# A change to a kernel

A Trainium2 kernel in raw Bass. Each change is traced through the code before it is run; then its result is given, and at the end why.

## The inputs

From the reference program:

~~~python
kernel_name = 'mk_adj_preln_d1_adj_r2_ff9b28'
_drawn_inputs = setup_inputs
def setup_inputs(seed: int=0):
    np.random.seed(seed)
    _w = jnp.asarray
    def _rec_inputs():
        import jax
        import jax.numpy as jnp
        _gk = jax.random.key(seed)
        x = -0.0005963 + 1.001 * jax.random.normal(jax.random.fold_in(_gk, 1), (2048, 256), jnp.float32)
        _w = (1.0 + jnp.arange(2048, dtype=jnp.float32)) ** (-0.5)
        _w = _w / _w.mean()
        _pij = jnp.clip(0.0078125 * _w[:, None] * _w[None, :], 0.0, 1.0)
        _a = jax.random.uniform(jax.random.fold_in(_gk, 2), (2048, 2048)) < _pij
        _af = _a.astype(jnp.float32)
        adj = _af
        return (x, adj)
    x, adj = _rec_inputs()
    def _L0_gnn_setup():
        import jax, jax.numpy as jnp
        import numpy as np
        N = 3072
        D_IN = 256
        D_OUT = 256
        DENSITY = 0.005
        key = jax.random.key(seed)
        ks = jax.random.split(key, 12)
        x = jax.random.normal(ks[0], (N, D_IN), dtype=jnp.float32)
        adj_a = (jax.random.uniform(ks[1], (N, N)) < DENSITY).astype(jnp.float32)
        adj_b = (jax.random.uniform(ks[2], (N, N)) < DENSITY).astype(jnp.float32)
        W_sa = jax.random.normal(ks[3], (D_IN, D_OUT), dtype=jnp.float32) * (1.414 / np.sqrt(D_IN + D_OUT))
        a_sa = jax.random.normal(ks[4], (1, 2 * D_OUT), dtype=jnp.float32) * (1.414 / np.sqrt(1 + 2 * D_OUT))
        stdv = 1.0 / np.sqrt(D_OUT)
        W_gcnb = jax.random.uniform(ks[5], (D_IN, D_OUT), minval=-stdv, maxval=stdv, dtype=jnp.float32)
        b_gcnb = jax.random.uniform(ks[6], (D_OUT,), minval=-stdv, maxval=stdv, dtype=jnp.float32)
        s = 1.0 / np.sqrt(2 * D_IN)
        Wa = jax.random.uniform(ks[7], (1, 2 * D_IN), minval=-s, maxval=s, dtype=jnp.float32)
        ba = jax.random.uniform(ks[8], (1,), minval=-s, maxval=s, dtype=jnp.float32)
        Wb = jax.random.uniform(ks[9], (1, 2 * D_IN), minval=-s, maxval=s, dtype=jnp.float32)
        bb = jax.random.uniform(ks[10], (1,), minval=-s, maxval=s, dtype=jnp.float32)
        return {'x': x, 'adj_a': adj_a, 'adj_b': adj_b, 'W_sa': W_sa, 'a_sa': a_sa, 'W_gcnb': W_gcnb, 'b_gcnb': b_gcnb, 'Wa': Wa, 'ba': ba, 'Wb': Wb, 'bb': bb}
    _L0_gnn_all = _L0_gnn_setup()
    _L0_gnn_in = {k: v for k, v in _L0_gnn_all.items() if k in ('W_sa', 'a_sa', 'W_gcnb', 'b_gcnb', 'Wa', 'ba', 'Wb', 'bb')}
    del _L0_gnn_all
    return {'x': x, 'adj': adj, 'L0_gnn_W_sa': _L0_gnn_in['W_sa'], 'L0_gnn_a_sa': _L0_gnn_in['a_sa'], 'L0_gnn_W_gcnb': _L0_gnn_in['W_gcnb'], 'L0_gnn_b_gcnb': _L0_gnn_in['b_gcnb'], 'L0_gnn_Wa': _L0_gnn_in['Wa'], 'L0_gnn_ba': _L0_gnn_in['ba'], 'L0_gnn_Wb': _L0_gnn_in['Wb'], 'L0_gnn_bb': _L0_gnn_in['bb']}
def setup_inputs(seed=0):
    import zlib
    import numpy as np
    out = dict(_drawn_inputs(seed))
    spreads = {}
    factors = {'L0_gnn_W_sa': 2.942, 'L0_gnn_a_sa': 8.0, 'L0_gnn_b_gcnb': 23.426, 'L0_gnn_Wa': 4.262}
    for name, (base, spread) in spreads.items():
        noise = np.random.default_rng([zlib.crc32(name.encode()), seed]).standard_normal(out[name].shape)
        drawn = base * np.exp(spread * noise) if base else spread * noise
        out[name] = jnp.asarray(drawn.astype(out[name].dtype))
    for name, factor in factors.items():
        out[name] = (out[name] * factor).astype(out[name].dtype)
    return out
~~~

## The kernel

This version passes the check below. Parts that the changes do not touch are left out, as marked.

~~~python
from contextlib import ExitStack
import math
import concourse.bass as bass
from concourse import mybir
F32 = mybir.dt.float32
F16 = mybir.dt.float16
ALU = mybir.AluOpType
ACT = mybir.ActivationFunctionType
P = 128
N = 2048
D = 256
NT = N // P
KT = D // P
GT = 4
NG = NT // GT
CW = 512
NC = N // CW
NPAIR = NT // 2
JP = NT // 2
NE = NC * JP
ZRING = 3
LAG = 2
ESLOT = 12
ADJ = 3
AGG = 3
BANK = 512
H_SCALE = 2.0 ** 8
W_SCALE = 2.0 ** 5
PROD = H_SCALE * W_SCALE
MV_SCALE = 2.0 ** 4
E_SCALE = 2.0 ** 15
FAR = 60000.0
LN_EPS = 1e-5
SUM_EPS = 1e-5
SLOPE = 0.01
CA, CB, SL, SR = range(4)
NX = 4
WA = D + NX
WG = D + 2
C_AVEC, C_WT = 0, 4
C_END = C_WT + KT * D
R_BAB, R_BIAS = 0, 2
R_END = R_BIAS + D
WARM = 7
UNITS = ((0, 1), (1, 2), (2, 4), (4, 6), (6, 8), (8, 10), (10, 12), (12, 14), (14, 16))
NU = len(UNITS)
SL_PARTS = ((0, 4), (4, 16))
SL_UNIT = 4
SL_BANKS = (2, 0)
SL_COLS = slice(BANK - P, BANK)
X_PARTS = ((0, 1), (1, 2), (2, 4), (4, 6), (6, 8), (8, 12), (12, 16))
WIDE_BANKS = (6, 2)
B_BANKS = (4, 6, 4, 4)
ADJ_PIECES = ((0, 0, 2), (0, 2, 4), (0, 4, 8), (0, 8, 12), (0, 12, 16), (1, 0, 8), (1, 8, 16), (2, 0, 8), (2, 8, 16), (3, 0, 8), (3, 8, 16))
def x_part(u):
    return next(i for i, (lo, hi) in enumerate(X_PARTS) if lo <= UNITS[u][0] < hi)
def piece_of(c, j):
    return next(i for i, (pc, lo, hi) in enumerate(ADJ_PIECES) if pc == c and lo <= j < hi)
def build(nc, x, adj_t, w_wide, w_post, consts, rows, sl_line, out):
    with ExitStack() as ctx:
        def sb(name, shape, dt):
            return ctx.enter_context(nc.sbuf_tensor(name, shape, dt))
        def sem(name):
            return ctx.enter_context(nc.semaphore(name))
        ps = ctx.enter_context(nc.psum_tensor("ps", [P, 8, BANK], F32))
        wa_sb = sb("wa_sb", [P, KT, WG], F32)
        wg_sb = sb("wg_sb", [P, KT, WG], F32)
        c_sb = sb("c_sb", [P, C_END], F32)
# ... lines 69 to 73 left out
        ident = sb("ident", [P, P], F32)
# ... lines 75 to 78 left out
        x_sb = sb("x_sb", [P, NT, D], F32)
# ... lines 80 to 85 left out
        nat_hi = sb("nat_hi", [P, NT, D], F16)
        nat_lo = sb("nat_lo", [P, NT, D], F16)
        mv_hi = sb("mv_hi", [P, NT, D + 2], F16)
        mv_lo = sb("mv_lo", [P, NT, D + 2], F16)
        exs = sb("exs", [P, NT, NX], F32)
        factor_l = sb("factor_l", [P, NT], F32)
        scale_a = sb("scale_a", [P, NT], F32)
        column = sb("column", [P, NT], F32)
        eps_col = sb("eps_col", [P, NT], F32)
        gate_c = sb("gate_c", [P, NT, 2], F32)
        sl_row = sb("sl_row", [P, N], F32)
        adj16 = sb("adj16", [P, ADJ, NT, CW], F16)
        e_hi = sb("e_hi", [P, 2 * ESLOT, CW], F16)
        e_lo = sb("e_lo", [P, 2 * ESLOT, CW], F16)
        h0t_hi = e_hi[:, 16:24, :].rearrange("p (k s) n -> p k (s n)", k=KT)
        h0t_lo = e_lo[:, 16:24, :].rearrange("p (k s) n -> p k (s n)", k=KT)
        zeros = e_hi[:, 0, :]
        z = sb("z", [P, ZRING, 2, CW], F32)
        far = sb("far", [P, 2, 2, CW], F16)
        agg_hi = sb("agg_hi", [P, AGG, KT, CW], F16)
        agg_lo = sb("agg_lo", [P, AGG, KT, CW], F16)
        gate_in = sb("gate_in", [P, 2, 2, 2], F32)
        gate_t = sb("gate_t", [P, 2, 2, 2], F32)
        gate_b = sb("gate_b", [P, 2, 2], F32)
        den = sb("den", [P, 2, 2], F32)
        rden = sb("rden", [P, 2, 2], F32)
        weight_a = sb("weight_a", [P, 2, 2], F32)
        part_b = sb("part_b", [P, 2, D], F32)
        sl_turn = [part_b[0:hi - lo, h, 0:P] for h, (lo, hi) in enumerate(SL_PARTS)]
        gated_b = sb("gated_b", [P, 2, 2, D], F32)
        logit = sb("logit", [P, 2, 2, D], F32)
        res = sb("res", [P, 2, 2, D], F32)
        x_landed = [sem(f"x_landed{i}") for i in range(len(X_PARTS))]
        x_back = [sem(f"x_back{g}") for g in range(NG)]
        wa_landed = sem("wa_landed")
        wg_landed = sem("wg_landed")
        rows_landed = sem("rows_landed")
        adj_landed = [sem(f"adj_landed{i}") for i in range(len(ADJ_PIECES))]
# ... lines 124 to 137 left out
        var_ready = sem("var_ready")
        rstd_ready = sem("rstd_ready")
        norm_ready = sem("norm_ready")
        h0_done = sem("h0_done")
        nat_high = sem("nat_high")
        nat_ready = sem("nat_ready")
        turned = sem("turned")
        h0t_high = sem("h0t_high")
        h0t_ready = sem("h0t_ready")
        wide_product = sem("wide_product")
        exs_ready = sem("exs_ready")
        factors_done = sem("factors_done")
        scales_ready = sem("scales_ready")
        mv_high = sem("mv_high")
        mv_ready = sem("mv_ready")
        column_done = sem("column_done")
        column_high = sem("column_high")
        narrow_ready = sem("narrow_ready")
        sl_turned = sem("sl_turned")
        sl_moved = sem("sl_moved")
        sl_stored = [sem(f"sl_stored{h}") for h in range(2)]
        sl_ready = [sem(f"sl_ready{h}") for h in range(2)]
        xh_ready = sem("xh_ready")
        b_done = sem("b_done")
# ... lines 162 to 179 left out
        a_read = sem("a_read")
        tanh_done = sem("tanh_done")
        res_ready = sem("res_ready")
        wt_sb = c_sb[:, C_WT:C_END].rearrange("p (k d) -> p k d", k=KT)
        wl_bank = ps[:, 7, 0:2 * KT].rearrange("p (k n) -> p k n", k=KT)
        last_halves = (slice(D // 2, D), slice(0, D // 2))
        last_banks = (3, 1)
        def turn_bank(u):
            n = (UNITS[u][1] - UNITS[u][0]) * P
            return ps[:, u % 2, 0:KT * n].rearrange("p (k n) -> p k n", k=KT)
        def h0t_cols(tile, u):
            return tile[:, :, UNITS[u][0] * P:UNITS[u][1] * P]
        def wide_bank(t):
            return WIDE_BANKS[t // 2 % 2] + t % 2
        block = ctx.enter_context(nc.Block())
        @block.sync
        def _(sp):
            def load_x(i):
                lo, hi = X_PARTS[i]
                sp.dma_start(x_sb[:, lo:hi, :], x[:, lo:hi, :]).then_inc(x_landed[i], 16)
            load_x(0)
            load_x(1)
            load_x(2)
            sp.dma_start(wa_sb[:, :, :], w_wide).then_inc(wa_landed, 16)
            sp.dma_start(c_sb[:, :], consts).then_inc(c_landed, 16)
            load_x(3)
            sp.wait_ge(x_landed[2], 16)
            load_x(4)
            sp.wait_ge(x_landed[3], 16)
            load_x(5)
            sp.wait_ge(x_landed[4], 16)
            load_x(6)
            sp.wait_ge(x_landed[6], 16)
            sp.dma_start(wg_sb[:, :, :], w_post).then_inc(wg_landed, 16)
            sp.dma_start(r_sb[:, :], rows).then_inc(rows_landed, 16)
            def sl_store(h):
                lo, hi = SL_PARTS[h]
                sp.wait_ge(sl_moved, h + 1)
                sp.dma_start(sl_line[lo * P:hi * P].rearrange("(t i) -> t i", i=P), sl_turn[h]).then_inc(sl_stored[h], 16)
            def sl_spread(h):
                sp.wait_ge(sl_stored[h], 16)
                part = slice(SL_PARTS[h][0] * P, SL_PARTS[h][1] * P)
                sp.dma_start(sl_row[:, part], sl_line[part].partition_broadcast(P)).then_inc(sl_ready[h], 16)
            sl_store(0)
            sl_spread(0)
            sl_store(1)
            sp.wait_ge(turned, NU)
            sp.wait_ge(nat_ready, NPAIR)
            for g in range(NG):
                ts = slice(g * GT, (g + 1) * GT)
                sp.dma_start(x_sb[:, ts, :], x[:, ts, :]).then_inc(x_back[g], 16)
            sl_spread(1)
            for p in range(NPAIR - 1):
                sp.wait_ge(res_ready, p + 1)
                sp.dma_start(out[:, 2 * p:2 * p + 2, :], res[:, p % 2, :, :]).then_inc(res_free[p % 2], 16)
            sp.wait_ge(res_ready, NPAIR)
            sp.dma_start(out[:, NT - 2, :], res[:, 1, 0, :]).then_inc(res_free[1], 16)
            for k, cols in enumerate(last_halves):
                sp.wait_ge(res_ready, NPAIR + 1 + k)
                sp.dma_start(out[:, NT - 1, cols], res[:, 1, 1, cols]).then_inc(res_free[1], 16)
            sp.wait_ge(res_free[0], 16 * (NPAIR // 2))
            sp.wait_ge(res_free[1], 16 * (NPAIR // 2 + 2))
        @block.gpsimd
        def _(pool):
            def load_adj(i):
                c, lo, hi = ADJ_PIECES[i]
                pool.dma_start(adj16[:, c % ADJ, lo:hi, :], adj_t[c, :, lo:hi, :]).then_inc(adj_landed[i], 16)
            def norms(u):
                ts = slice(*UNITS[u])
                pool.wait_ge(var_ready, u + 1)
                pool.tensor_tensor(rstd[:, ts], var_s[:, ts], power[:, 0:UNITS[u][1] - UNITS[u][0]], ALU.pow).then_inc(rstd_ready, 1)
                pool.wait_ge(rstd_ready, u + 1)
                pool.tensor_tensor(shift[:, ts], neg_mean[:, ts], rstd[:, ts], ALU.mult).then_inc(norm_ready, 1)
            pool.memset(power[:, :], -0.5).then_inc(ident_ready, 1)
            pool.memset(ident[:, :], 0.0).then_inc(ident_ready, 1)
            pool.wait_ge(ident_ready, 2)
            pool.affine_select(out=ident[:, :], in_=ident[:, :], compare_op=ALU.not_equal, fill=1.0,
                               base=0, pattern=[[-1, P]], channel_multiplier=1).then_inc(ident_ready, 1)
            pool.wait_ge(x_landed[0], 16)
            load_adj(0)
            norms(0)
            norms(1)
            load_adj(1)
            norms(2)
            load_adj(2)
            norms(3)
            load_adj(3)
            norms(4)
            load_adj(4)
            norms(5)
            norms(6)
            load_adj(5)
            norms(7)
            norms(8)
            load_adj(6)
            load_adj(7)
            load_adj(8)
            pool.wait_ge(scales_ready, NPAIR)
            pool.tensor_scalar(column[:, :], scale_a[:, :], PROD, None, ALU.mult).then_inc(column_done, 1)
            pool.wait_ge(column_done, 1)
            pool.tensor_copy(mv_hi[:, :, D], column[:, :]).then_inc(column_high, 1)
            pool.wait_ge(column_high, 1)
            pool.tensor_tensor(mv_lo[:, :, D], column[:, :], mv_hi[:, :, D], ALU.subtract).then_inc(narrow_ready, 1)
            pool.wait_ge(factors_done, 1)
            pool.tensor_scalar(eps_col[:, :], factor_l[:, :], SUM_EPS * E_SCALE * MV_SCALE, None, ALU.mult)
            pool.wait_ge(rows_landed, 16)
            for m in range(2):
                ins = pool.tensor_scalar(gate_c[:, :, m], exs[:, :, CA + m], r_sb[:, R_BAB + m:R_BAB + m + 1], None, ALU.add)
            ins.then_inc(narrow_ready, 1)
            pool.wait_ge(b_done, 1)
            pool.wait_ge(far_ready, JP)
            load_adj(9)
            load_adj(10)
        @block.scalar
        def _(act):
            def h0_tiles(u):
                act.wait_ge(norm_ready, u + 1)
                for t in range(*UNITS[u]):
                    act.activation(x_sb[:, t, :], x_sb[:, t, :], ACT.Relu, bias=shift[:, t:t + 1],
                                   scale=rstd[:, t:t + 1]).then_inc(h0_done, 1)
            def h0t_highs(u):
                act.wait_ge(turned, u + 1)
                act.activation(h0t_cols(h0t_hi, u), turn_bank(u), ACT.Copy).then_inc(h0t_high, 1)
            def nat_highs(p):
                ts = slice(2 * p, 2 * p + 2)
                act.wait_ge(h0_done, 2 * p + 2)
                act.activation(nat_hi[:, ts, :], x_sb[:, ts, :], ACT.Copy).then_inc(nat_high, 1)
            def mv_highs(p):
                act.wait_ge(exs_ready, p + 1)
                if p == SL_UNIT - 1:
                    sl_lines(0)
                act.activation(scale_a[:, 2 * p:2 * p + 2], exs[:, 2 * p:2 * p + 2, SR], ACT.Exp, bias=log_s[:, 0:1],
                               scale=-SLOPE).then_inc(scales_ready, 1)
                act.wait_ge(scales_ready, p + 1)
                for t in range(2 * p, 2 * p + 2):
                    act.activation(mv_hi[:, t, 0:D], ps[:, wide_bank(t), 0:D], ACT.Copy,
                                   scale=scale_a[:, t:t + 1]).then_inc(mv_high, 1)
            def sl_lines(h):
                act.wait_ge(sl_turned, h + 1)
                act.activation(sl_turn[h], ps[0:SL_PARTS[h][1] - SL_PARTS[h][0], SL_BANKS[h], SL_COLS], ACT.Copy).then_inc(sl_moved, 1)
            def agg_highs(c):
                act.wait_ge(b_done, c + 1)
                if c >= AGG:
                    act.wait_ge(post_product, 2 * (c - AGG) + 2)
                bank = B_BANKS[c]
                act.activation(agg_hi[:, c % AGG, :, :], ps[:, bank:bank + 2, :], ACT.Copy, scale=1.0 / H_SCALE)\
                    .then_inc(agg_high, 1)
            def act_exp(n):
                act.wait_ge(z_done, n + 1)
                act.activation(z[:, n % ZRING, :, :], z[:, n % ZRING, :, :], ACT.Exp, bias=log_e[:, 0:1],
                               scale=SLOPE - 1.0).then_inc(exp_done, 1)
            def act_high(n):
                if n >= ESLOT:
                    act.wait_ge(e_used, n - ESLOT + 1)
                elif n == 8:
                    act.wait_ge(wide_product, NT)
                act.wait_ge(exp_done, n + 1)
                s = 2 * (n % ESLOT)
                act.activation(e_hi[:, s:s + 2, :], z[:, n % ZRING, :, :], ACT.Copy).then_inc(e_high, 1)
            def half_added(g):
                xs = x_sb[:, g * GT:(g + 1) * GT, :]
                act.wait_ge(x_back[g], 16)
                act.activation(xs, xs, ACT.Copy, bias=0.5).then_inc(xh_ready, 1)
            def gates(p):
                act.wait_ge(gate_arg, p + 1)
                if p >= 2:
                    act.wait_ge(weight_done, p - 1)
                act.activation(gate_t[:, p % 2, :, :], gate_in[:, p % 2, :, :], ACT.Tanh, scale=0.5).then_inc(gate_tanh, 1)
            def gated(p):
                act.wait_ge(b_read, p + 1)
                act.wait_ge(gate_b_done, p + 1)
                if p >= 2:
                    act.wait_ge(a_read, p - 1)
                for q in range(2):
                    ins = act.activation(gated_b[:, p % 2, q, :], part_b[:, q, :], ACT.Copy, scale=gate_b[:, p % 2, q:q + 1])
                ins.then_inc(b_gated, 1)
            def squashed(p, n, q=slice(0, 2), cols=slice(0, D)):
                act.wait_ge(a_read, n + 1)
                act.activation(logit[:, p % 2, q, cols], logit[:, p % 2, q, cols], ACT.Tanh, scale=0.25).then_inc(tanh_done, 1)
            act.wait_ge(consts_ready, 1)
            act.activation(table[:, :], log_e[:, :], ACT.Exp)
# ... lines 361 to 363 left out
            h0t_highs(1)
            h0_tiles(2)
            nat_highs(0)
            nat_highs(1)
            h0t_highs(2)
            mv_highs(0)
            h0_tiles(3)
            nat_highs(2)
            for p in range(1, NPAIR):
                if p + 1 < NPAIR:
                    h0t_highs(p + 2)
                if p + 2 < NPAIR:
                    h0_tiles(p + 3)
                    nat_highs(p + 2)
                mv_highs(p)
            act.activation(factor_l[:, :], exs[:, :, SL], ACT.Exp, scale=SLOPE).then_inc(factors_done, 1)
            agg_highs(0)
            sl_lines(1)
            act.wait_ge(wg_landed, 16)
            act.activation(wg_hi[:, :, :], wg_sb[:, :, :], ACT.Copy, scale=W_SCALE).then_inc(wg_high, 1)
            for n in range(NE):
                act_exp(n)
                if n >= 1:
                    act_high(n - 1)
                if n in (2, 3, 4):
                    half_added(n - 2)
                if n == 6:
                    agg_highs(1)
                    half_added(3)
                if n == 10:
                    agg_highs(2)
                    gates(0)
                if n == 11:
                    gated(0)
                if n == 13:
                    gates(1)
                if n == 14:
                    gated(1)
# ... lines 402 to 430 left out
        def _(dve):
# ... lines 432 to 434 left out
            def moments(u):
                lo, hi = UNITS[u]
                dve.wait_ge(x_landed[x_part(u)], 16)
                for t in range(lo, hi):
                    dve.bn_stats(stats[:, t, :], x_sb[:, t, :]).then_inc(stats_done, 1)
                for t in range(lo, hi):
                    dve.wait_ge(stats_done, t + 1)
                    dve.bn_aggr(mean_var[:, t, :], stats[:, t, :]).then_inc(moments_done, 1)
                dve.wait_ge(moments_done, hi)
                dve.tensor_scalar(neg_mean[:, lo:hi], mean_var[:, lo:hi, 0], -1.0, None, ALU.mult)
                dve.tensor_scalar(var_s[:, lo:hi], mean_var[:, lo:hi, 1], LN_EPS, H_SCALE ** -2, ALU.add, ALU.mult)\
                    .then_inc(var_ready, 1)
            def w_wide():
                dve.wait_ge(wa_landed, 16)
                dve.tensor_scalar(wa_hi[:, :, 0:WG], wa_sb[:, :, :], W_SCALE, None, ALU.mult).then_inc(wa_high, 1)
                dve.wait_ge(wa_high, 1)
                dve.scalar_tensor_tensor(out=wa_lo[:, :, 0:WG], in0=wa_sb[:, :, :], scalar=W_SCALE, in1=wa_hi[:, :, 0:WG],
                                         op0=ALU.mult, op1=ALU.subtract).then_inc(wa_low, 1)
            def w_scores():
                dve.wait_ge(wl_product, 1)
                dve.tensor_scalar(wa_hi[:, :, WG:WA], wl_bank, W_SCALE, None, ALU.mult).then_inc(wl_high, 1)
                dve.wait_ge(wl_high, 1)
                dve.scalar_tensor_tensor(out=wa_lo[:, :, WG:WA], in0=wl_bank, scalar=W_SCALE, in1=wa_hi[:, :, WG:WA],
                                         op0=ALU.mult, op1=ALU.subtract).then_inc(wa_ready, 1)
            def w_post_low():
                dve.wait_ge(wg_high, 1)
                dve.scalar_tensor_tensor(out=wg_lo[:, :, :], in0=wg_sb[:, :, :], scalar=W_SCALE, in1=wg_hi[:, :, :],
                                         op0=ALU.mult, op1=ALU.subtract).then_inc(wg_ready, 1)
            def h0t_lows(u):
                dve.wait_ge(h0t_high, u + 1)
                dve.tensor_tensor(h0t_cols(h0t_lo, u), turn_bank(u), h0t_cols(h0t_hi, u), ALU.subtract).then_inc(h0t_ready, 1)
            def nat_lows(p):
                ts = slice(2 * p, 2 * p + 2)
                dve.wait_ge(nat_high, p + 1)
                dve.tensor_tensor(nat_lo[:, ts, :], x_sb[:, ts, :], nat_hi[:, ts, :], ALU.subtract).then_inc(nat_ready, 1)
            def narrow_results(p):
                bank = wide_bank(2 * p)
                dve.wait_ge(wide_product, 2 * p + 2)
                dve.tensor_scalar(exs[:, 2 * p:2 * p + 2, :], ps[:, bank:bank + 2, D:D + NX], 1.0 / PROD, None, ALU.mult)\
                    .then_inc(exs_ready, 1)
            def mv_lows(p):
                for t in range(2 * p, 2 * p + 2):
                    dve.wait_ge(mv_high, t + 1)
                    dve.scalar_tensor_tensor(out=mv_lo[:, t, 0:D], in0=ps[:, wide_bank(t), 0:D],
                                             scalar=scale_a[:, t:t + 1], in1=mv_hi[:, t, 0:D],
                                             op0=ALU.mult, op1=ALU.subtract).then_inc(mv_ready, 1)
            def agg_lows(c):
                dve.wait_ge(agg_high, c + 1)
                bank = B_BANKS[c]
                dve.scalar_tensor_tensor(out=agg_lo[:, c % AGG, :, :], in0=ps[:, bank:bank + 2, :], scalar=1.0 / H_SCALE,
                                         in1=agg_hi[:, c % AGG, :, :], op0=ALU.mult, op1=ALU.subtract).then_inc(agg_ready, 1)
            def dve_far(n):
                c, j = n // JP, 2 * (n % JP)
                dve.wait_ge(adj_landed[piece_of(c, j)], 16)
                if n >= 2:
                    dve.wait_ge(z_done, n - 1)
                dve.tensor_scalar(far[:, n % 2, :, :], adj16[:, c % ADJ, j:j + 2, :], -FAR, FAR, ALU.mult, ALU.add)\
                    .then_inc(far_ready, 1)
            def dve_z(n):
                c, j = n // JP, 2 * (n % JP)
                if j == 0:
                    dve.wait_ge(sl_ready[min(c, 1)], 16)
                if n >= ZRING:
                    dve.wait_ge(e_ready, n - ZRING + 1)
                dve.wait_ge(far_ready, n + 1)
                for u in range(2):
                    ins = dve.scalar_tensor_tensor(out=z[:, n % ZRING, u, :], in0=sl_row[:, c * CW:(c + 1) * CW],
                                                   scalar=exs[:, j + u, SR:SR + 1], in1=far[:, n % 2, u, :],
                                                   op0=ALU.add, op1=ALU.max)
                ins.then_inc(z_done, 1)
            def dve_low(n):
                dve.wait_ge(e_high, n + 1)
                s = 2 * (n % ESLOT)
                dve.tensor_tensor(e_lo[:, s:s + 2, :], z[:, n % ZRING, :, :], e_hi[:, s:s + 2, :], ALU.subtract)\
                    .then_inc(e_ready, 1)
            def b_parts(p):
# ... lines 511 to 522 left out
            def b_gates(p):
                dve.wait_ge(gate_tanh, p + 1)
                if p >= 2:
                    dve.wait_ge(b_gated, p - 1)
                dve.tensor_scalar(gate_b[:, p % 2, :], gate_t[:, p % 2, :, 1], 1.0, None, ALU.add).then_inc(gate_b_done, 1)
            def a_weights(p, n, done, q=slice(0, 2)):
                s = p % 2
                ts = slice(2 * p + q.start, 2 * p + q.stop)
                banks = slice(2 * s + q.start, 2 * s + q.stop)
                dve.wait_ge(a_done, done)
                dve.tensor_tensor(den[:, s, q], ps[:, banks, D], eps_col[:, ts], ALU.add).then_inc(den_done, 1)
                dve.wait_ge(den_done, n + 1)
                dve.reciprocal(rden[:, s, q], den[:, s, q]).then_inc(rden_done, 1)
                dve.wait_ge(rden_done, n + 1)
                dve.scalar_tensor_tensor(out=weight_a[:, s, q], in0=gate_t[:, s, q, 0], scalar=1.0, in1=rden[:, s, q],
                                         op0=ALU.add, op1=ALU.mult).then_inc(weight_done, 1)
            def logits(p, n, q=range(2)):
                s = p % 2
                dve.wait_ge(weight_done, n + 1)
                dve.wait_ge(b_gated, p + 1)
                if p >= 2:
                    dve.wait_ge(res_ready, p - 1)
                for qq in q:
                    ins = dve.scalar_tensor_tensor(out=logit[:, s, qq, :], in0=ps[:, 2 * s + qq, 0:D],
                                                   scalar=weight_a[:, s, qq:qq + 1], in1=gated_b[:, s, qq, :],
                                                   op0=ALU.mult, op1=ALU.add)
                ins.then_inc(a_read, 1)
            def results(p, n, q=slice(0, 2), cols=slice(0, D)):
                s = p % 2
                dve.wait_ge(tanh_done, n + 1)
                if p >= 2:
                    dve.wait_ge(res_free[s], 16 * (p // 2))
                if p == 0:
                    dve.wait_ge(xh_ready, NG)
                ts = slice(2 * p + q.start, 2 * p + q.stop)
                dve.scalar_tensor_tensor(out=res[:, s, q, cols], in0=logit[:, s, q, cols], scalar=0.5, in1=x_sb[:, ts, cols],
                                         op0=ALU.mult, op1=ALU.add).then_inc(res_ready, 1)
            def a_side(p):
                a_weights(p, p, p + 1)
                logits(p, p)
# ... lines 563 to 570 left out
            moments(3)
            narrow_results(0)
            nat_lows(1)
            h0t_lows(2)
            moments(4)
            mv_lows(0)
            for p in range(1, NPAIR):
                if p + 1 < NPAIR:
                    nat_lows(p + 1)
                if p > 1:
                    mv_lows(p - 1)
                if p + 4 < NU:
                    moments(p + 4)
                narrow_results(p)
                if p + 1 < NPAIR:
                    h0t_lows(p + 2)
            mv_lows(NPAIR - 1)
            agg_lows(0)
            w_post_low()
            dve_far(0)
            for n in range(NE):
                if n + 1 < NE:
                    dve_far(n + 1)
                dve_z(n)
                if n >= LAG:
                    dve_low(n - LAG)
                if n == 7:
                    agg_lows(1)
                if n == 10:
                    b_parts(0)
                    agg_lows(2)
                if n == 11:
                    b_gates(0)
                if n == 13:
                    a_side(0)
                    b_parts(1)
# ... lines 607 to 653 left out
        def _(pe):
            three = [(k, a, b) for k in range(KT) for a, b in ((0, 0), (0, 1), (1, 0))]
            h0t = (h0t_hi, h0t_lo)
            wa2 = (wa_hi, wa_lo)
            wg2 = (wg_hi, wg_lo)
            nat = (nat_hi, nat_lo)
            agg = (agg_hi, agg_lo)
            def turn(u):
                if u >= 2:
                    pe.wait_ge(h0t_ready, u - 1)
                for t in range(*UNITS[u]):
                    pe.wait_ge(h0_done, t + 1)
                    for k in range(KT):
                        cols = slice((t - UNITS[u][0]) * P, (t - UNITS[u][0] + 1) * P)
                        ins = pe.transpose(turn_bank(u)[:, k, cols], x_sb[:, t, k * P:(k + 1) * P], ident[:, :])
                ins.then_inc(turned, 1)
            def wide_part(t, cols):
                for i, (k, a, b) in enumerate(three):
                    ins = pe.matmul(ps[:, wide_bank(t), cols], h0t[a][:, k, t * P:(t + 1) * P],
                                    wa2[b][:, k, cols], start=(i == 0), stop=(i == len(three) - 1))
                return ins
            def wide(u):
                pe.wait_ge(h0t_ready, u + 1)
                if u == 1:
                    pe.wait_ge(wa_ready, 1)
                for t in range(*UNITS[u]):
                    if t >= 4:
                        pe.wait_ge(mv_ready, t - 3)
                    if t == UNITS[SL_UNIT][0]:
                        sl_lines(0)
                    wide_part(t, slice(0, WA)).then_inc(wide_product, 1)
            def sl_lines(h):
                lo, hi = SL_PARTS[h]
                pe.wait_ge(exs_ready, hi // 2)
                pe.transpose(ps[0:hi - lo, SL_BANKS[h], SL_COLS], exs[:, lo:hi, SL], ident[:, :]).then_inc(sl_turned, 1)
            def b_half(c, j, h):
                for k in range(KT):
                    ins = pe.matmul(ps[:, B_BANKS[c] + k, :], nat[h][:, j, k * P:(k + 1) * P],
                                    adj16[:, c % ADJ, j, :], start=(j == 0 and h == 0), stop=(j == NT - 1 and h == 1))
                if j == NT - 1 and h == 1:
                    ins.then_inc(b_done, 1)
            def b_pair(p):
                for h in range(2):
                    pe.wait_ge((nat_high, nat_ready)[h], p + 1)
                    for j in range(2 * p, 2 * p + 2):
                        if h == 0:
                            pe.wait_ge(adj_landed[piece_of(0, j)], 16)
                        b_half(0, j, h)
            def b_products(c, j0, j1):
                if j0 == 0 and c == 1:
                    pe.wait_ge(mv_ready, NT - 2)
                if j0 == 0 and c >= 2:
                    pe.wait_ge(agg_ready, 1 if c == 2 else 3)
                for j in range(j0, j1):
                    pe.wait_ge(adj_landed[piece_of(c, j)], 16)
                    b_half(c, j, 0)
                    b_half(c, j, 1)
            def post(p):
                c, pr = p // 2, p % 2
                if p == 0:
                    pe.wait_ge(wg_ready, 1)
                    pe.wait_ge(agg_ready, 2)
                else:
                    pe.wait_ge(b_read, p)
                    pe.wait_ge(agg_ready, c + 1)
                for q in range(2):
                    cols = slice((2 * pr + q) * P, (2 * pr + q + 1) * P)
                    for i, (k, a, b) in enumerate(three):
                        ins = pe.matmul(ps[:, 6 + q, 0:WG], agg[a][:, c % AGG, k, cols], wg2[b][:, k, :],
                                        start=(i == 0), stop=(i == len(three) - 1))
                ins.then_inc(post_product, 1)
            def a_products(bank, c, j, tile, cols=slice(0, D + 1)):
                s = (2 * (c * JP + j // 2)) % (2 * ESLOT) + j % 2
                i1 = slice(tile * P, (tile + 1) * P)
                pe.matmul(ps[:, bank, cols], e_hi[:, s, i1], mv_lo[:, j, cols], start=(j == 0), stop=False)
                pe.matmul(ps[:, bank, cols], e_hi[:, s, i1], mv_hi[:, j, cols], start=False, stop=False)
                return pe.matmul(ps[:, bank, cols], e_lo[:, s, i1], mv_hi[:, j, cols], start=False, stop=(j == NT - 1))
            def a_pair(p):
                c, pr = p // 2, p % 2
                if p == 0:
                    pe.wait_ge(sl_moved, 2)
                    pe.wait_ge(narrow_ready, 1)
                    pe.wait_ge(mv_ready, NT)
                if p >= 2:
                    pe.wait_ge(a_read, p - 1)
                for j in range(NT):
                    if j % 2 == 0 and pr == 0:
                        pe.wait_ge(e_ready, c * JP + j // 2 + 1)
                    for q in range(2):
                        ins = a_products(2 * (p % 2) + q, c, j, 2 * pr + q)
                    if j == NT - 1:
                        ins.then_inc(a_done, 1)
                    elif j % 2 == 1 and pr == 1:
                        ins.then_inc(e_used, 1)
                    if j == NT // 2:
                        post(p)
            def last_pair():
                p, c = NPAIR - 1, NC - 1
                pe.wait_ge(a_read, p - 1)
                for j in range(NT):
                    ins = a_products(2, c, j, 2)
                    if j == NT // 2:
                        post(p)
                ins.then_inc(a_done, 1)
                for k, cols in enumerate(last_halves):
                    if k == 1:
                        pe.wait_ge(a_read, p)
                    width = D // 2 + (1 if k == 0 else 0)
                    for j in range(NT):
                        ins = a_products(last_banks[k], c, j, 3, slice(cols.start, cols.start + width))
                    ins.then_inc(a_done, 1)
            def warm(count, cols=BANK):
                for i in range(count):
                    pe.matmul(ps[:, 6, 0:cols], zeros[:, 0:P], zeros[:, 0:cols], start=True, stop=True)
# ... lines 768 to 780 left out
            for k in range(KT):
                for m in range(KT):
                    ins = pe.matmul(wl_bank[:, k, :], wt_sb[:, m, k * P:(k + 1) * P],
                                    c_sb[:, C_AVEC + 2 * m:C_AVEC + 2 * m + 2], start=(m == 0), stop=(m == KT - 1))
            ins.then_inc(wl_product, 1)
            warm(3, P)
            pe.wait_ge(h0t_ready, 1)
            pe.wait_ge(wa_low, 1)
            wide_part(0, slice(0, WG))
            wide(1)
            wide_part(0, slice(WG, WA)).then_inc(wide_product, 1)
            turn(2)
            b_pair(0)
            for p in range(1, NPAIR):
                b_pair(p)
                if p + 1 < NPAIR:
                    turn(p + 2)
                wide(p + 1)
            b_products(1, 0, 4)
            pe.wait_ge(h0t_ready, NU)
            sl_lines(1)
            b_products(1, 4, 16)
            b_products(2, 0, 16)
            a_pair(0)
            a_pair(1)
            b_products(3, 0, 16)
            for p in range(2, NPAIR - 1):
                a_pair(p)
            last_pair()
def kernel(x, adj, L0_gnn_W_sa, L0_gnn_a_sa, L0_gnn_W_gcnb, L0_gnn_b_gcnb, L0_gnn_Wa, L0_gnn_ba, L0_gnn_Wb, L0_gnn_bb):
    import numpy as np
    import concourse.bacc as bacc
# ... lines 813 to 828 left out
    args = [nc.dram_tensor(k, v.shape, mybir.dt.from_np(v.dtype), kind="ExternalInput").ap() for k, v in arrays.items()]
    out = nc.dram_tensor("out", (P, NT, D), F32, kind="ExternalOutput").ap()
    sl_line = nc.dram_tensor("sl_line", (N,), F32, kind="Internal").ap()
# ... lines 832 to 835 left out
~~~

## The check

Each version is built for the chip and then run in the instruction-level simulator with its race detector on. The run must end, and the outputs must be finite and agree with the reference within bounds. A version can fail by a data race, a semaphore race, a deadlock, NaN or inf, wrong values, a read of memory that it has not written, or a refusal by the build. The simulator fills memory that was never written with NaN and refuses most reads of bytes that still belong to an earlier tile.

## Change 1, to the kernel above

~~~diff
--- before.py
+++ after.py
@@ -44,12 +44,15 @@
 WARM = 7
 UNITS = ((0, 1), (1, 2), (2, 4), (4, 6), (6, 8), (8, 10), (10, 12), (12, 14), (14, 16))
 NU = len(UNITS)
-SL_PARTS = ((0, 4), (4, 16))
-SL_UNIT = 4
-SL_BANKS = (2, 0)
+SL_PARTS = ((0, 8), (8, 16))
+SL_UNIT = 5
+SL_BANKS = (6, 0)
 SL_COLS = slice(BANK - P, BANK)
 X_PARTS = ((0, 1), (1, 2), (2, 4), (4, 6), (6, 8), (8, 12), (12, 16))
-WIDE_BANKS = (6, 2)
+LATE = 3
+ONTIME = NPAIR - LATE
+NTURN = NU - LATE
+WIDE_BANKS = (6, 2, 6, 2, 6, 2, 0, 2)
 B_BANKS = (4, 6, 4, 4)
 ADJ_PIECES = ((0, 0, 2), (0, 2, 4), (0, 4, 8), (0, 8, 12), (0, 12, 16), (1, 0, 8), (1, 8, 16), (2, 0, 8), (2, 8, 16), (3, 0, 8), (3, 8, 16))
 def x_part(u):
@@ -97,8 +100,8 @@
         adj16 = sb("adj16", [P, ADJ, NT, CW], F16)
         e_hi = sb("e_hi", [P, 2 * ESLOT, CW], F16)
         e_lo = sb("e_lo", [P, 2 * ESLOT, CW], F16)
-        h0t_hi = e_hi[:, 16:24, :].rearrange("p (k s) n -> p k (s n)", k=KT)
-        h0t_lo = e_lo[:, 16:24, :].rearrange("p (k s) n -> p k (s n)", k=KT)
+        h0t_hi = e_hi[:, 16:24, :].rearrange("p s (a k n) -> p (s a) k n", k=KT, n=P)
+        h0t_lo = e_lo[:, 16:24, :].rearrange("p s (a k n) -> p (s a) k n", k=KT, n=P)
         zeros = e_hi[:, 0, :]
         z = sb("z", [P, ZRING, 2, CW], F32)
         far = sb("far", [P, 2, 2, CW], F16)
@@ -111,7 +114,7 @@
         rden = sb("rden", [P, 2, 2], F32)
         weight_a = sb("weight_a", [P, 2, 2], F32)
         part_b = sb("part_b", [P, 2, D], F32)
-        sl_turn = [part_b[0:hi - lo, h, 0:P] for h, (lo, hi) in enumerate(SL_PARTS)]
+        sl_turn = [c_sb[0:hi - lo, C_WT + h * P:C_WT + (h + 1) * P] for h, (lo, hi) in enumerate(SL_PARTS)]
         gated_b = sb("gated_b", [P, 2, 2, D], F32)
         logit = sb("logit", [P, 2, 2, D], F32)
         res = sb("res", [P, 2, 2, D], F32)
@@ -144,6 +147,7 @@
         turned = sem("turned")
         h0t_high = sem("h0t_high")
         h0t_ready = sem("h0t_ready")
+        h0t_landed = [sem(f"h0t_landed{p}") for p in range(ONTIME, NPAIR)]
         wide_product = sem("wide_product")
         exs_ready = sem("exs_ready")
         factors_done = sem("factors_done")
@@ -186,11 +190,11 @@
         last_banks = (3, 1)
         def turn_bank(u):
             n = (UNITS[u][1] - UNITS[u][0]) * P
-            return ps[:, u % 2, 0:KT * n].rearrange("p (k n) -> p k n", k=KT)
-        def h0t_cols(tile, u):
-            return tile[:, :, UNITS[u][0] * P:UNITS[u][1] * P]
+            return ps[:, u % 2, 0:KT * n].rearrange("p (t k n) -> p t k n", k=KT, n=P)
+        def h0t_tiles(tile, u):
+            return tile[:, UNITS[u][0]:UNITS[u][1], :, :]
         def wide_bank(t):
-            return WIDE_BANKS[t // 2 % 2] + t % 2
+            return WIDE_BANKS[t // 2] + t % 2
         block = ctx.enter_context(nc.Block())
         @block.sync
         def _(sp):
@@ -220,14 +224,27 @@
                 sp.wait_ge(sl_stored[h], 16)
                 part = slice(SL_PARTS[h][0] * P, SL_PARTS[h][1] * P)
                 sp.dma_start(sl_row[:, part], sl_line[part].partition_broadcast(P)).then_inc(sl_ready[h], 16)
+            def turn_by_dma(p):
+                ts = slice(2 * p, 2 * p + 2)
+                for have, nat, h0t in ((nat_high, nat_hi, h0t_hi), (nat_ready, nat_lo, h0t_lo)):
+                    sp.wait_ge(have, p + 1)
+                    sp.dma_start(h0t[:, ts, :, :].rearrange("p t k n -> p (t k) n"),
+                                 nat[:, ts, :].rearrange("p t d -> p (t d)"),
+                                 transpose=True).then_inc(h0t_landed[p - ONTIME], 16)
+            turn_by_dma(ONTIME)
             sl_store(0)
+            turn_by_dma(ONTIME + 1)
             sl_spread(0)
-            sl_store(1)
-            sp.wait_ge(turned, NU)
+            for p in range(ONTIME + 2, NPAIR):
+                turn_by_dma(p)
+            for p in range(ONTIME, NPAIR):
+                sp.wait_ge(h0t_landed[p - ONTIME], 32)
+            sp.wait_ge(turned, NTURN)
             sp.wait_ge(nat_ready, NPAIR)
             for g in range(NG):
                 ts = slice(g * GT, (g + 1) * GT)
                 sp.dma_start(x_sb[:, ts, :], x[:, ts, :]).then_inc(x_back[g], 16)
+            sl_store(1)
             sl_spread(1)
             for p in range(NPAIR - 1):
                 sp.wait_ge(res_ready, p + 1)
@@ -267,10 +284,12 @@
             norms(4)
             load_adj(4)
             norms(5)
+            load_adj(5)
             norms(6)
-            load_adj(5)
             norms(7)
             norms(8)
+            for p in range(ONTIME, NPAIR):
+                pool.wait_ge(h0t_landed[p - ONTIME], 32)
             load_adj(6)
             load_adj(7)
             load_adj(8)
@@ -299,7 +318,7 @@
                                    scale=rstd[:, t:t + 1]).then_inc(h0_done, 1)
             def h0t_highs(u):
                 act.wait_ge(turned, u + 1)
-                act.activation(h0t_cols(h0t_hi, u), turn_bank(u), ACT.Copy).then_inc(h0t_high, 1)
+                act.activation(h0t_tiles(h0t_hi, u), turn_bank(u), ACT.Copy).then_inc(h0t_high, 1)
             def nat_highs(p):
                 ts = slice(2 * p, 2 * p + 2)
                 act.wait_ge(h0_done, 2 * p + 2)
@@ -370,26 +389,32 @@
             h0_tiles(3)
             nat_highs(2)
             for p in range(1, NPAIR):
-                if p + 1 < NPAIR:
+                if p + 2 < NTURN:
                     h0t_highs(p + 2)
                 if p + 2 < NPAIR:
                     h0_tiles(p + 3)
                     nat_highs(p + 2)
-                mv_highs(p)
-            act.activation(factor_l[:, :], exs[:, :, SL], ACT.Exp, scale=SLOPE).then_inc(factors_done, 1)
+                if p < ONTIME:
+                    mv_highs(p)
             agg_highs(0)
-            sl_lines(1)
             act.wait_ge(wg_landed, 16)
             act.activation(wg_hi[:, :, :], wg_sb[:, :, :], ACT.Copy, scale=W_SCALE).then_inc(wg_high, 1)
             for n in range(NE):
                 act_exp(n)
                 if n >= 1:
                     act_high(n - 1)
-                if n in (2, 3, 4):
-                    half_added(n - 2)
+                if n == 2:
+                    mv_highs(5)
+                if n == 3:
+                    mv_highs(6)
+                if n == 5:
+                    mv_highs(7)
+                    act.activation(factor_l[:, :], exs[:, :, SL], ACT.Exp, scale=SLOPE).then_inc(factors_done, 1)
+                if n in (4, 7, 8, 9):
+                    half_added((4, 7, 8, 9).index(n))
                 if n == 6:
                     agg_highs(1)
-                    half_added(3)
+                    sl_lines(1)
                 if n == 10:
                     agg_highs(2)
                     gates(0)
@@ -462,7 +487,7 @@
                                          op0=ALU.mult, op1=ALU.subtract).then_inc(wg_ready, 1)
             def h0t_lows(u):
                 dve.wait_ge(h0t_high, u + 1)
-                dve.tensor_tensor(h0t_cols(h0t_lo, u), turn_bank(u), h0t_cols(h0t_hi, u), ALU.subtract).then_inc(h0t_ready, 1)
+                dve.tensor_tensor(h0t_tiles(h0t_lo, u), turn_bank(u), h0t_tiles(h0t_hi, u), ALU.subtract).then_inc(h0t_ready, 1)
             def nat_lows(p):
                 ts = slice(2 * p, 2 * p + 2)
                 dve.wait_ge(nat_high, p + 1)
@@ -493,7 +518,7 @@
             def dve_z(n):
                 c, j = n // JP, 2 * (n % JP)
                 if j == 0:
-                    dve.wait_ge(sl_ready[min(c, 1)], 16)
+                    dve.wait_ge(sl_ready[c // 2], 16)
                 if n >= ZRING:
                     dve.wait_ge(e_ready, n - ZRING + 1)
                 dve.wait_ge(far_ready, n + 1)
@@ -577,14 +602,14 @@
             for p in range(1, NPAIR):
                 if p + 1 < NPAIR:
                     nat_lows(p + 1)
-                if p > 1:
+                if 1 < p <= ONTIME:
                     mv_lows(p - 1)
                 if p + 4 < NU:
                     moments(p + 4)
-                narrow_results(p)
-                if p + 1 < NPAIR:
+                if p < ONTIME:
+                    narrow_results(p)
+                if p + 2 < NTURN:
                     h0t_lows(p + 2)
-            mv_lows(NPAIR - 1)
             agg_lows(0)
             w_post_low()
             dve_far(0)
@@ -594,6 +619,17 @@
                 dve_z(n)
                 if n >= LAG:
                     dve_low(n - LAG)
+                if n == 2:
+                    narrow_results(5)
+                if n == 3:
+                    mv_lows(5)
+                    narrow_results(6)
+                if n == 4:
+                    mv_lows(6)
+                if n == 5:
+                    narrow_results(7)
+                if n == 6:
+                    mv_lows(7)
                 if n == 7:
                     agg_lows(1)
                 if n == 10:
@@ -664,16 +700,18 @@
                 for t in range(*UNITS[u]):
                     pe.wait_ge(h0_done, t + 1)
                     for k in range(KT):
-                        cols = slice((t - UNITS[u][0]) * P, (t - UNITS[u][0] + 1) * P)
-                        ins = pe.transpose(turn_bank(u)[:, k, cols], x_sb[:, t, k * P:(k + 1) * P], ident[:, :])
+                        ins = pe.transpose(turn_bank(u)[:, t - UNITS[u][0], k, :], x_sb[:, t, k * P:(k + 1) * P], ident[:, :])
                 ins.then_inc(turned, 1)
             def wide_part(t, cols):
                 for i, (k, a, b) in enumerate(three):
-                    ins = pe.matmul(ps[:, wide_bank(t), cols], h0t[a][:, k, t * P:(t + 1) * P],
+                    ins = pe.matmul(ps[:, wide_bank(t), cols], h0t[a][:, t, k, :],
                                     wa2[b][:, k, cols], start=(i == 0), stop=(i == len(three) - 1))
                 return ins
             def wide(u):
-                pe.wait_ge(h0t_ready, u + 1)
+                if u < NTURN:
+                    pe.wait_ge(h0t_ready, u + 1)
+                else:
+                    pe.wait_ge(h0t_landed[u - NTURN], 32)
                 if u == 1:
                     pe.wait_ge(wa_ready, 1)
                 for t in range(*UNITS[u]):
@@ -701,7 +739,7 @@
                         b_half(0, j, h)
             def b_products(c, j0, j1):
                 if j0 == 0 and c == 1:
-                    pe.wait_ge(mv_ready, NT - 2)
+                    pe.wait_ge(mv_ready, 2 * ONTIME)
                 if j0 == 0 and c >= 2:
                     pe.wait_ge(agg_ready, 1 if c == 2 else 3)
                 for j in range(j0, j1):
@@ -793,14 +831,20 @@
             b_pair(0)
             for p in range(1, NPAIR):
                 b_pair(p)
-                if p + 1 < NPAIR:
+                if p + 2 < NTURN:
                     turn(p + 2)
-                wide(p + 1)
-            b_products(1, 0, 4)
-            pe.wait_ge(h0t_ready, NU)
+                if p + 1 < NTURN:
+                    wide(p + 1)
+            b_products(1, 0, 8)
+            wide(6)
+            b_products(1, 8, 12)
+            pe.wait_ge(h0t_ready, NTURN)
+            wide(7)
+            b_products(1, 12, 16)
+            wide(8)
+            b_products(2, 0, 4)
             sl_lines(1)
-            b_products(1, 4, 16)
-            b_products(2, 0, 16)
+            b_products(2, 4, 16)
             a_pair(0)
             a_pair(1)
             b_products(3, 0, 16)
~~~

### Trace

1. Hunks in order.
 - Constants: `SL_PARTS` is halved to 8+8, `SL_UNIT` is 5, `SL_BANKS` is (6, 0). `LATE`=3, `ONTIME`=5 and `NTURN`=6 are new. `WIDE_BANKS` holds one entry per pair.
 - `h0t_hi`/`h0t_lo` are laid out per tile (t, k, n). `sl_turn` moves from `part_b` to `c_sb`. Three semaphores `h0t_landed` are new. `turn_bank` is reshaped.
 - SP: `turn_by_dma` for pairs 5..7; `sl_store(1)` moves after the x reload.
 - Pool: `load_adj(5)` moves up; waits on `h0t_landed` precede `load_adj(6)`.
 - ACT and DVE: the wide results of pairs 5..7, `factor_l` and `sl_lines(1)` move into the n loop; `half_added` moves.
 - `dve_z` waits on `sl_ready[c // 2]`.
 - PE: turns stop at unit 5; `wide(6..8)` sit between the b products.

2. Layout. `e_hi[:, 16:24, :]` is 8 slots of 512, so a=2 and the view is [128, 16, 2, 128]. `turn_bank` for two tiles is 2·2·128 = 512 fp32, exactly one bank. Transposes write `[:, t - UNITS[u][0], k, :]`, and `h0t_tiles` reads t, k, n in the same order. `wide_part` takes `[:, t, k, :]`, 128 columns. The shapes agree.

3. Is the DMA transpose legal and right? The source is `nat_hi[:, ts, :]` as [128, 512] fp16; the destination is [128, 4, 128] with contiguous rows, in SBUF. The Trainium skill's DMA page asks for a HWDGE queue, an SBUF destination, 2-byte data and a partition count that is a multiple of 16. SP, fp16 and 128 satisfy these. Block (t k) of 128 source columns becomes [128 d, 128 n], the layout the matmul needs. All six come from SP, so there is one transposing stream. The exact shape convention of `transpose=True` for a 3-D destination is not printed and remains a residual risk. Values: `nat_hi` is fp16 of h0 and `nat_lo` the residue, the same split the PE path makes.

4. `h0t_landed[i]` gets 16+16, and every wait is for 32, so no partial mix of the two DMAs can satisfy it. The source waits are `nat_high`≥p+1 and `nat_ready`≥p+1, and `nat_*` is not rewritten.

5. PSUM banks for wide: pairs 0..7 use 6,2,6,2,6,2,0,2. t=10 (bank 2) waits `mv_ready`≥7, which covers tile 6; t=11 waits 8, covering tile 7. t=12 (bank 0) follows `h0t_ready`≥6, so all turn reads of banks 0 and 1 have ended. t=14 waits 11 and t=15 waits 12, covering tiles 10 and 11. Chunk 1 of b takes banks 6,7 after `mv_ready`≥10, which covers tiles 8 and 9. Each reuse has its release.

6. `sl_lines(0)`: before tile 8 (bank 6), after `mv_ready`≥5 and `exs_ready`≥4, PE transposes into bank 6, columns 384..511. Tile 8 then writes columns 0..259 of that bank. Does ACT read during that write? ACT reads at p == 4 after `exs_ready`≥5, hence after `wide_product`≥10, so tiles 8 and 9 are complete. `start` clears bits only, not the transposed data. The b product of chunk 1 comes after `mv_high` of tile 9, which follows that read on ACT.

7. `sl_lines(1)`: bank 0 after `exs_ready`≥8. That increment comes from `narrow_results(7)` at DVE n=5, after `mv_lows(6)` at n=4 read bank 0. Could that read still run? The increment is on a later DVE instruction than that read, and the DVE queue is strict FIFO. `a_pair(0)` overwrites bank 0 only after `sl_moved`≥2, and bank 2 comes later than `mv_ready`≥16.

8. `sl_turn` in `c_sb`: C_WT..C_WT+255 holds the wt matrix, read in printed code by the wl matmuls. ACT writes it after `sl_turned`, from a later PE instruction; the skill says matmuls complete in program order. The DMA's fill completed before wl. Columns 4..259 fit within 516, and h=0 and h=1 are disjoint. SP stores after `sl_moved`.

9. `sl_row`: chunks 0 and 1 use columns 0..1023, which is part 0 (8·128 = 1024). Chunks 2 and 3 use part 1. `sl_ready[c // 2]` matches: n=0 and 8 wait on index 0, n=16 on index 1.

10. `dve_z` reads `exs[:, j + u, SR]`, now filled inside the loop. n=5 reads tiles 10, 11, written at n=2. Is there more than program order? `mv_lows(5)` at n=3 waits `mv_high`≥11, which ACT increments after `exs_ready`≥6. n=6 follows `mv_lows(6)` at n=4, likewise through 7. n=7 follows `mv_lows(7)` at n=6, through 8. Each read has a semaphore chain.

11. Deadlock, front part. DVE p=4: `narrow_results(4)` needs `wide(5)`. That needs `h0t_ready`≥6 (`h0t_lows(5)`, DVE p=3) and `exs_ready`≥4 (also p=3). ACT p=3 does `h0t_highs(5)` before `mv_highs(3)`; PE p=3 does `turn(5)` before `wide(4)`. `mv_lows(4)` runs at p=5, giving `mv_ready` 10. `nat_lows(7)` runs at p=6, so SP's `turn_by_dma(7)` does not need the n loop. Pool's waits on `h0t_landed` then pass, and `load_adj(6)` issues.

12. Deadlock, n loop. ACT n=2: `mv_highs(5)` needs `narrow_results(5)` at DVE n=2; this needs `dve_low(0)`, whose `act_high(0)` ran at n=1, and `wide(6)`, which needs piece 5, `mv_ready`≥10 and a landed transpose. ACT n=3 pairs with DVE n=3: `act_high(2)` precedes `mv_highs(6)`, while `mv_lows(5)` needs only ACT n=2. `wide(7)` needs `mv_ready`≥10 at most. `wide(8)` needs 12, given at DVE n=3. DVE n=5 then yields `exs_ready` 8 and ACT n=5 `mv_highs(7)`. ACT n=6 waits `b_done`≥2, met by `b_products(1, 12, 16)`, and `sl_turned`≥2, after `b_products(2, 0, 4)`, which needs only `agg_ready`≥1 and piece 7. `a_pair(0)` then needs `mv_ready`≥16 (DVE n=6) and `narrow_ready`≥1 from Pool after `scales_ready` 8. `post(0)` needs `agg_ready`≥2 at n=7 and `e_ready`≥5. `gates(0)` at n=10 depends on that post. No cycle.

13. Aliasing of e slots 16..23: `act_high(8)` waits `wide_product`≥16, and `dve_low(8)` follows `e_high`≥9. The last h0t reader is `wide(8)`, so no e value lands early.

14. x reload: SP waits `turned`≥6 (all remaining turns), `nat_ready`≥8. ACT's `half_added` at n=4,7,8,9 gives `xh_ready` 4. SP reaches the reload before `sl_store(1)`, so ACT n=4 does not wait on something behind n=6.

15. Unseen: `b_parts`, part of `kernel` and other left-out lines; `part_b` loses an earlier user.

16. Weighing: no fault was found. The riskiest new access is the SP transpose into the e slots, ordered by the 32-count wait before `wide(6..8)` and by `wide_product`≥16 before reuse. The loop-filled `exs` read is closed by the `mv_high` waits. The forecast is a pass, with the transpose's shape rule as the main doubt.

Verdict before the run: it passes the check (chance of passing: 80 in 100).

### Result

The version passed the check.

## Why change 1 passed

A near version failed with a data race:

~~~text
PsumBankConflict: PSUM bank conflict (core 0): Activation READ(ps) and the earlier PE WRITE(ps) both use PSUM bank 2, partitions 0-31, and nothing orders them: the earlier instruction is PE instruction #134 and engine Activation is only synchronized with PE instructions through #125.
Prior Instruction I-1385 :  PE Matmult wait:S[exs_ready]>=4 out=[dt.float32@ps_set+1408:[[4096, 8], [1, 128]]] in=[dt.float32@ident_set:[[128, 128], [1, 128]], dt.float32@exs_set+2:[[64, 128], [4, 8]]] start_tensor_calc=True stop_tensor_calc=True is_transpose=True tile_size=(128, 32) tile_position=(0, 0)  update:S[sl_turned]++1
[cut]
~~~

From that version to this one:

~~~diff
--- before.py
+++ after.py
@@ -47,5 +47,5 @@
 SL_PARTS = ((0, 8), (8, 16))
 SL_UNIT = 5
-SL_BANKS = (2, 0)
+SL_BANKS = (6, 0)
 SL_COLS = slice(BANK - P, BANK)
 X_PARTS = ((0, 1), (1, 2), (2, 4), (4, 6), (6, 8), (8, 12), (12, 16))
@@ -115,5 +115,5 @@
         weight_a = sb("weight_a", [P, 2, 2], F32)
         part_b = sb("part_b", [P, 2, D], F32)
-        sl_turn = [part_b[0:hi - lo, h, 0:P] for h, (lo, hi) in enumerate(SL_PARTS)]
+        sl_turn = [c_sb[0:hi - lo, C_WT + h * P:C_WT + (h + 1) * P] for h, (lo, hi) in enumerate(SL_PARTS)]
         gated_b = sb("gated_b", [P, 2, 2, D], F32)
         logit = sb("logit", [P, 2, 2, D], F32)
~~~

The place where the near version broke is the bank that `sl_lines(0)` transposes into on PE just before tile 8. Two engines must not be in one PSUM bank and 32-partition quadrant at once, even at disjoint columns. That rule is the Trainium skill's PSUM page, and the message applies it.

The near version set `SL_BANKS = (2, 0)`. Its message names PE I-1385, the transpose that waits `exs_ready>=4` and writes offset 1408, which is bank 2, column 384. The other side is an Activation read of bank 2, not identified in the cut text. It is likely `mv_highs(3)` reading tile 6, since `WIDE_BANKS` puts pair 3 in bank 2. Both follow `exs_ready` 4, so nothing orders them. PE's earlier wait at t=8 is `mv_ready` ≥ 5, which covers tiles 0 to 4 and leaves tile 6 open.

Here `SL_BANKS = (6, 0)`. The other line that differs moves `sl_turn`, an SBUF buffer, and does not bear on this message. Bank 6 was last held by tile 4, and `pe.wait_ge(mv_ready, t - 3)` with t=8 runs before `sl_lines(0)`, so tile 4's ACT and DVE reads have ended.

In the kernel before the change, bank 2 was safe: the transpose came at t=6 after `mv_ready` ≥ 3, which covers tile 2, bank 2's holder then. Moving it to tile 8 removed that cover.

The trace in hindsight. The forecast was right. Step 8 is loose in placing the wt matrix in C_WT..C_WT+255, since it runs on to C_WT+511 (KT * D is 512 columns), which changes nothing. Step 6 decides the case: it names bank 6 and the `mv_ready` ≥ 5 wait before the transpose. It then tests only the readers and writers that come after the transpose. It does not say that 5 covers tile 4, the bank's previous holder, which is the fact the near version lacked; step 5 counts such releases for the wide tiles and for chunk 1 of b, not for this transpose. The pass settles, for the simulator, step 3's doubt about the shape convention of `transpose=True` with a 3-D destination; on a chip that is not run. Step 15 leaves `b_parts` and other left-out lines unexamined, and the conclusion does not depend on a guess about them.

To carry over. When a change moves a PSUM write to a later tile or another bank, find which tile last used that bank and check that a wait before the write counts that tile's readers on every engine, even where the columns differ.
